# A change to a kernel

A Trainium2 kernel in Tile for eight cores. Each change is traced through the code before it is run; then its result is given, and at the end why.

## The reference

~~~python
import numpy as np
import jax
import jax.numpy as jnp
def _softmax(x, axis=-1):
    return jax.nn.softmax(x, axis=axis)
def _gelu(x):
    return jax.nn.gelu(x, approximate=True)
def _silu(x):
    return jax.nn.silu(x)
def _sigmoid(x):
    return jax.nn.sigmoid(x)
def _layernorm(x, axis=-1, eps=1e-05):
    m = jnp.mean(x, axis=axis, keepdims=True)
    v = jnp.var(x, axis=axis, keepdims=True)
    return (x - m) / jnp.sqrt(v + eps)
def _scatter_add(tgt, idx, src, axis=0):
    return tgt.at[idx].add(src)
def _segment_sum(src, seg, n):
    return jax.ops.segment_sum(src, seg, n)
kernel_name = 'mk_sandwich_d1_jaxref_r8_2447eb'
def setup_float32(seed: int=0):
    np.random.seed(seed)
    _w = jnp.asarray
    def _L0_attn_setup():
        import jax, jax.numpy as jnp
        import numpy as np
        EMBED_DIM = 256
        N_HEADS = 16
        HEAD_DIM = EMBED_DIM // N_HEADS
        B, T = (2, 256)
        def rope(x, pos):
            half = HEAD_DIM // 2
            freqs = 10000.0 ** (-jnp.arange(half, dtype=jnp.float32) / half)
            theta = pos[:, None].astype(jnp.float32) * freqs[None, :]
            sin = jnp.sin(theta)[None, None, :, :]
            cos = jnp.cos(theta)[None, None, :, :]
            x1 = x[..., 0::2]
            x2 = x[..., 1::2]
            return jnp.concatenate([x1 * cos - x2 * sin, x1 * sin + x2 * cos], axis=-1)
        key = jax.random.key(0)
        k1, k2, k3, k4, k5 = jax.random.split(key, 5)
        bound_qkv = 1.0 / np.sqrt(EMBED_DIM)
        return {'x': jax.random.normal(k1, (B, T, EMBED_DIM), dtype=jnp.float32), 'w_qkv': jax.random.uniform(k2, (3 * EMBED_DIM, EMBED_DIM), minval=-bound_qkv, maxval=bound_qkv), 'b_qkv': jax.random.uniform(k3, (3 * EMBED_DIM,), minval=-bound_qkv, maxval=bound_qkv), 'w_out': jax.random.uniform(k4, (EMBED_DIM, EMBED_DIM), minval=-bound_qkv, maxval=bound_qkv), 'b_out': jax.random.uniform(k5, (EMBED_DIM,), minval=-bound_qkv, maxval=bound_qkv)}
    _L0_attn_in = _L0_attn_setup()
    def _L0_ffn_setup():
        import jax, jax.numpy as jnp
        import numpy as np
        B, S, D, H = (4, 256, 256, 1024)
        def fwht(x):
            orig_shape = x.shape
            n = orig_shape[-1]
            x = x.reshape(-1, n)
            h = 1
            while h < n:
                xb = x.reshape(-1, n // (2 * h), 2, h)
                a = xb[:, :, 0, :]
                b = xb[:, :, 1, :]
                x = jnp.stack([a + b, a - b], axis=2).reshape(-1, n)
                h *= 2
            scale = jnp.asarray(1.0 / np.sqrt(n), dtype=x.dtype)
            return (x * scale).reshape(orig_shape)
        key = jax.random.key(0)
        kx, k1, k2, k3 = jax.random.split(key, 4)
        x = jax.random.normal(kx, (B, S, D), dtype=jnp.float32)
        W1 = jax.random.normal(k1, (H, D), dtype=jnp.float32) * (1.0 / np.sqrt(D))
        W2 = jax.random.normal(k2, (D, H), dtype=jnp.float32) * (1.0 / np.sqrt(H))
        W3 = jax.random.normal(k3, (H, D), dtype=jnp.float32) * (1.0 / np.sqrt(D))
        return {'x': x, 'W1': W1, 'W2': W2, 'W3': W3}
    _L0_ffn_in = _L0_ffn_setup()
    _d = {'L0_attn_x': _L0_attn_in['x'], 'L0_attn_w_qkv': _L0_attn_in['w_qkv'], 'L0_attn_b_qkv': _L0_attn_in['b_qkv'], 'L0_attn_w_out': _L0_attn_in['w_out'], 'L0_attn_b_out': _L0_attn_in['b_out'], 'L0_ffn_W1': _L0_ffn_in['W1'], 'L0_ffn_W2': _L0_ffn_in['W2'], 'L0_ffn_W3': _L0_ffn_in['W3']}
    _x0 = _d['L0_attn_x']
    _d['L0_attn_x'] = jax.random.normal(jax.random.fold_in(jax.random.key(0), 1), (4, 512, 256), dtype=_x0.dtype)
    del _x0
    return _d
def reference_float32(L0_attn_x, L0_attn_w_qkv, L0_attn_b_qkv, L0_attn_w_out, L0_attn_b_out, L0_ffn_W1, L0_ffn_W2, L0_ffn_W3):
    def _L0_attn_ref(x, w_qkv, b_qkv, w_out, b_out):
        import jax, jax.numpy as jnp
        import numpy as np
        EMBED_DIM = 256
        N_HEADS = 16
        HEAD_DIM = EMBED_DIM // N_HEADS
        B, T = (2, 256)
        def rope(x, pos):
            half = HEAD_DIM // 2
            freqs = 10000.0 ** (-jnp.arange(half, dtype=jnp.float32) / half)
            theta = pos[:, None].astype(jnp.float32) * freqs[None, :]
            sin = jnp.sin(theta)[None, None, :, :]
            cos = jnp.cos(theta)[None, None, :, :]
            x1 = x[..., 0::2]
            x2 = x[..., 1::2]
            return jnp.concatenate([x1 * cos - x2 * sin, x1 * sin + x2 * cos], axis=-1)
        Bn, Tn, D = x.shape
        qkv = x @ w_qkv.T + b_qkv
        q, k, v = jnp.split(qkv, 3, axis=-1)
        def reshape(t):
            return t.reshape(Bn, Tn, N_HEADS, HEAD_DIM).transpose(0, 2, 1, 3)
        q, k, v = map(reshape, (q, k, v))
        pos = jnp.arange(Tn)
        q = rope(q, pos)
        k = rope(k, pos)
        scale = HEAD_DIM ** (-0.5)
        attn = jnp.einsum('bhqd,bhkd->bhqk', q, k) * scale
        causal = jnp.triu(jnp.ones((Tn, Tn), dtype=bool), k=1)
        attn = jnp.where(causal[None, None], -jnp.inf, attn)
        attn = jax.nn.softmax(attn, axis=-1)
        out = jnp.einsum('bhqk,bhkd->bhqd', attn, v)
        out = out.transpose(0, 2, 1, 3).reshape(Bn, Tn, D)
        return out @ w_out.T + b_out
    def _L0_ffn_ref(x, W1, W2, W3):
        import jax, jax.numpy as jnp
        import numpy as np
        B, S, D, H = (4, 256, 256, 1024)
        def fwht(x):
            orig_shape = x.shape
            n = orig_shape[-1]
            x = x.reshape(-1, n)
            h = 1
            while h < n:
                xb = x.reshape(-1, n // (2 * h), 2, h)
                a = xb[:, :, 0, :]
                b = xb[:, :, 1, :]
                x = jnp.stack([a + b, a - b], axis=2).reshape(-1, n)
                h *= 2
            scale = jnp.asarray(1.0 / np.sqrt(n), dtype=x.dtype)
            return (x * scale).reshape(orig_shape)
        up_gate = jnp.einsum('bsd,hd->bsh', x, W1)
        up_lin = jnp.einsum('bsd,hd->bsh', x, W3)
        hidden = jax.nn.silu(up_gate) * up_lin
        hidden = fwht(hidden)
        out = jnp.einsum('bsh,dh->bsd', hidden, W2)
        return out
    x = L0_attn_x
    x = x + _layernorm(_L0_attn_ref(_layernorm(x, axis=-1), L0_attn_w_qkv, L0_attn_b_qkv, L0_attn_w_out, L0_attn_b_out), axis=-1)
    x = x + _layernorm(_L0_ffn_ref(_layernorm(x, axis=-1), L0_ffn_W1, L0_ffn_W2, L0_ffn_W3), axis=-1)
    return x
_drawn_inputs = setup_float32
def setup_float32(seed=0):
    import zlib
    import numpy as np
    out = dict(_drawn_inputs(seed))
    spreads = {}
    factors = {}
    for name, (base, spread) in spreads.items():
        noise = np.random.default_rng([zlib.crc32(name.encode()), seed]).standard_normal(out[name].shape)
        drawn = base * np.exp(spread * noise) if base else spread * noise
        out[name] = jnp.asarray(drawn.astype(out[name].dtype))
    for name, factor in factors.items():
        out[name] = (out[name] * factor).astype(out[name].dtype)
    return out
def setup_inputs():
    return {k: jnp.asarray(v).astype(jnp.bfloat16) for k, v in setup_float32(0).items()}
def reference(**inputs):
    out = reference_float32(**{k: v.astype(jnp.float32) for k, v in inputs.items()})
    return jax.tree.map(lambda v: v.astype(jnp.bfloat16), out)
~~~

## The kernel

This version passes the check below.

~~~python
from contextlib import ExitStack
import numpy as np
import ml_dtypes
import concourse.bass as bass
import concourse.tile as tile
from concourse import mybir
from concourse.replica_groups import (
    PhysicalAddress,
    get_dma_mask_from_physical,
    logical_to_physical_core_id,
)
BF = mybir.dt.bfloat16
F32 = mybir.dt.float32
ACT = mybir.ActivationFunctionType
ALU = mybir.AluOpType
NP_BF = ml_dtypes.bfloat16
EPS = 1e-5
def input_shard_spec():
    return {
        "L0_attn_x": (("core_a", "core_b"), None, None),
        "L0_ffn_W1": (("core_a", "core_b", "hbm"), None),
        "L0_ffn_W2": (("core_a", "core_b", "hbm"), None),
        "L0_ffn_W3": (("core_a", "core_b", "hbm"), None),
    }
C_ID, C_R, C_H, C_ONE, C_I32 = 0, 128, 256, 384, 448
N_CA = 448 + 8 * 256
B_MASK, B_SEL, B_CS = 0, 128, 192
N_CB = 192 + 1024
def _had(n):
    had = np.array([[1.0]])
    while had.shape[0] < n:
        had = np.block([[had, had], [had, -had]])
    return had
def _const_a():
    a = np.zeros((128, N_CA), np.float32)
    a[:, C_ID:C_ID + 128] = np.eye(128)
    for i in range(64):
        a[2 * i + 1, C_R + 2 * i] = -1.0
        a[2 * i, C_R + 2 * i + 1] = 1.0
    a[:, C_H:C_H + 128] = _had(128) / 32.0
    a[:, C_ONE:C_ONE + 16] = 1.0
    a[:, C_ONE + 48:C_ONE + 64] = 1.0
    h8 = _had(8)
    for s in range(8):
        for o in range(8):
            a[:32, C_I32 + s * 256 + o * 32:C_I32 + s * 256 + (o + 1) * 32] = h8[o, s] * np.eye(32)
    return a.astype(NP_BF)
def _rope(pos):
    freqs = 10000.0 ** (-np.arange(8, dtype=np.float64) / 8)
    th = freqs[(np.arange(128) % 16) // 2][:, None] * pos[None, :]
    return np.cos(th), np.sin(th)
def _const_cs():
    c, s = _rope(np.arange(512.0))
    return np.concatenate([c, s], axis=1).astype(NP_BF)
def _const_b():
    out = np.zeros((2, 128, N_CB), np.float32)
    for p in range(2):
        c, s_ = _rope(2.0 * np.arange(256) + p)
        odd = (np.arange(128) // 16) % 2
        for T in range(2):
            for v in range(2):
                for s, tab in enumerate((c, s_)):
                    o = B_CS + T * 512 + v * 256 + s * 128
                    out[p, :, o:o + 128] = tab[:, T * 128:(T + 1) * 128] * (odd == v)[:, None]
        m = np.arange(128)[:, None] <= 2 * np.arange(64)[None, :] + p
        out[p, :, B_MASK:B_MASK + 64] = m
        out[p, :, B_MASK + 64:B_MASK + 128] = m
        for i in range(64):
            out[p, 2 * i + p, B_SEL + i] = 1.0
    return out.astype(NP_BF)
def _const_m():
    out = np.zeros((2, 128, 1040), np.float32)
    for p in range(2):
        out[p, :, 1024:] = np.arange(128)[:, None] // 32 == (np.arange(16)[None, :] % 8) // 2
        for T in range(2):
            out[p, :, T * 512:(T + 1) * 512] = np.where(np.arange(512)[None, :] <= 256 * T + 2 * np.arange(128)[:, None] + p, 0.0, -1e30)
    return out
def kernel(tc, ins, outs):
    nc = tc.nc
    x, wqkv, bqkv = ins["L0_attn_x"], ins["L0_attn_w_qkv"], ins["L0_attn_b_qkv"]
    wout, bout = ins["L0_attn_w_out"], ins["L0_attn_b_out"]
    w1, w2, w3 = ins["L0_ffn_W1"], ins["L0_ffn_W2"], ins["L0_ffn_W3"]
    out = outs[0]
    ca_d = nc.inline_tensor(_const_a(), name="const_a")
    cs_d = nc.inline_tensor(_const_cs(), name="const_cs")
    cb_d = nc.inline_tensor(_const_b(), name="const_b")
    cm_d = nc.inline_tensor(_const_m(), name="const_m")
    GROUPS = [list(range(8))]
    E = mybir.EngineType
    ALL = {E.PE, E.Activation, E.DVE, E.Pool, E.SP}
    with ExitStack() as st:
        sb = st.enter_context(tc.sbuf_pool(name="sb", bufs=1))
        wk = st.enter_context(tc.sbuf_pool(name="wk", bufs=2))
        ps = st.enter_context(tc.psum_pool(name="ps", bufs=1))
        manual = ExitStack()
        manual.enter_context(tc.manual_schedule(engines=ALL))
        def psS(dt=F32, shape=(128, 2, 512)):
            return ps.tile(list(shape), dt, name="psS", tag="S", bufs=2)
        def psB(dt=F32, shape=(128, 512)):
            return ps.tile(list(shape), dt, name="psB", tag="B", bufs=4)
        xk = sb.tile([128, 4, 256], BF, name="xk")
        xs = x[0, :, :].rearrange("(t p) d -> p t d", p=128)
        ca = sb.tile([128, C_I32], BF, name="ca")
        ca8 = sb.tile([32, 2048], BF, name="ca8")
        cb = sb.tile([128, N_CB], BF, name="cb")
        cs = sb.tile([128, 2, 512], BF, name="cs")
        brow = sb.tile([128, 512], BF, name="brow")
        bqk = sb.tile([128, 512], BF, name="bqk")
        bcol = sb.tile([128, 2], BF, name="bcol")
        w13 = sb.tile([128, 2, 256], BF, name="w13")
        w2c = sb.tile([32, 1024], BF, name="w2c")
        wo = sb.tile([128, 2, 256], BF, name="wo")
        borow = sb.tile([1, 256], BF, name="borow")
        xr = sb.tile([128, 2, 256], BF, name="xr")
        csv = cs_d[:, :].rearrange("p (s t) -> p s t", s=2)
        wqv = wqkv[:, :].rearrange("(two g f) d -> f g two d", f=128, g=2)
        wq = sb.tile([128, 2, 2, 256], BF, name="wq")
        wv = sb.tile([128, 2, 256], BF, name="wv")
        nc.gpsimd.memset(brow[:], 0.0)
        nc.gpsimd.memset(bqk[:], 0.0)
        nc.sync.dma_start(out=xk[:, 0:2, :], in_=xs[:, 0:2, :])
        nc.scalar.dma_start(out=ca[:, 0:256], in_=ca_d[:, 0:256])
        nc.scalar.dma_start(out=wq[:, 0, :, :], in_=wqv[:, 0, 0:2, :])
        nc.scalar.dma_start(out=wq[:, 1, :, :], in_=wqv[:, 1, 0:2, :])
        nc.scalar.preload_act_table_set("natural_log_exp_and_others")
        pid = nc.sync.partition_id()
        par = pid % 2
        cbp = cb_d[bass.ds(par, 1), :, :].rearrange("o p c -> (o p) c")
        nc.sync.dma_start(out=cb[:, 0:B_CS + 512], in_=cbp[:, 0:B_CS + 512])
        nc.sync.dma_start(out=brow[0:1, :], in_=bqkv[0:512].rearrange("(o f) -> o f", o=1))
        nc.sync.dma_start(out=cs[:, :, 0:256], in_=csv[:, :, 0:256])
        nc.sync.dma_start(out=xk[:, 2:4, :], in_=xs[:, 2:4, :])
        nc.sync.dma_start(out=w13[:, 0, :], in_=w1[:, :])
        nc.sync.dma_start(out=w13[:, 1, :], in_=w3[:, :])
        nc.sync.dma_start(out=w2c[:], in_=w2[:, :])
        nc.sync.dma_start(out=ca8[:], in_=ca_d[0:32, C_I32:])
        nc.sync.dma_start(out=wv[:], in_=wqkv[512:768, :].rearrange("(r f) d -> f r d", f=128))
        nc.sync.dma_start(out=ca[:, 256:C_I32], in_=ca_d[:, 256:C_I32])
        nc.sync.dma_start(out=cs[:, :, 256:512], in_=csv[:, :, 256:512])
        nc.sync.dma_start(out=cb[:, B_CS + 512:], in_=cbp[:, B_CS + 512:])
        nc.sync.dma_start(out=wo[:], in_=wout[:, :].rearrange("(r f) d -> f r d", f=128))
        nc.sync.dma_start(out=borow[:], in_=bout[:].rearrange("(o f) -> o f", o=1))
        cm = sb.tile([128, 1040], F32, name="cm")
        with nc.allow_non_contiguous_dma(reason="small bias columns"):
            nc.sync.dma_start(out=bcol[:], in_=bqkv[512:768].rearrange("(r f) -> f r", f=128))
        nc.sync.dma_start(
            out=xr[:],
            in_=x[0, :, :].rearrange("(T q two) d -> q T two d", T=2, q=128, two=2)[:, :, bass.ds(par, 1), :].rearrange("q T o d -> q T (o d)"),
        )
        nc.sync.dma_start(out=cm[:], in_=cm_d[bass.ds(par, 1), :, :].rearrange("o p c -> (o p) c"))
        ident = ca[:, C_ID:C_ID + 128]
        warm = sb.tile([128, 512], BF, name="warm")
        nc.vector.memset(warm[:], 0.0)
        onerow = sb.tile([128, 256], BF, name="onerow")
        nc.vector.memset(onerow[:], 1.0)
        eps_t = sb.tile([128, 1], F32, name="eps_t")
        nc.vector.memset(eps_t[:], EPS)
        vp = sb.tile([128, 4, 16, 32], BF, name="vp")
        nc.gpsimd.memset(vp[:], 0.0)
        mhalf = sb.tile([128, 2], F32, name="mhalf")
        nc.gpsimd.memset(mhalf[:], -0.5)
        def warm_pe(n, p=None):
            p = psB() if p is None else p
            for _ in range(n):
                nc.tensor.matmul(p[:], warm[:, 0:128], warm[:], start=True, stop=True)
        def warm_s(n, cnt):
            for i in range(cnt):
                nc.tensor.matmul(pS[n][:, i % 2, 448:512], warm[:, 0:128], warm[:, 0:64], start=True, stop=True)
        def ln_rstd(mv, n, name):
            rs = wk.tile([128, n], F32, name="rs_" + name)
            nc.gpsimd.tensor_scalar(rs[:], mv[:, :, 1], EPS, None, ALU.add)
            nc.gpsimd.tensor_tensor(rs[:], rs[:], mhalf[:, 0:n], ALU.pow)
            return rs
        def ln_bn(src_list, name, between=lambda: None):
            n = len(src_list)
            stt = wk.tile([128, n, 6], F32, name="bst_" + name)
            mv = wk.tile([128, n, 2], F32, name="mv_" + name)
            for i, s in enumerate(src_list):
                nc.vector.bn_stats(stt[:, i, :], s)
            between()
            for i in range(n):
                nc.vector.bn_aggr(mv[:, i, :], stt[:, i, :])
            return mv
        def ln_rstd_act(mv, n, name):
            lnv = wk.tile([128, n], F32, name="lnv_" + name)
            nc.scalar.activation(lnv[:], mv[:, :, 1], ACT.Ln, bias=eps_t[:])
            rs = wk.tile([128, n], F32, name="rs_" + name)
            nc.scalar.activation(rs[:], lnv[:], ACT.Exp, scale=-0.5)
            return rs
        wT = sb.tile([128, 2, 2, 2, 256], BF, name="wT")
        def prep_wqk_mm(g):
            pw = psS(F32, (128, 2, 2, 256))
            for k in range(2):
                for w in range(2):
                    nc.tensor.matmul(pw[:, k, w, :], wq[:, g, w, k * 128:(k + 1) * 128], ca[:, C_ID:C_ID + 256], start=True, stop=True)
            return pw
        wvT = sb.tile([128, 2, 256], BF, name="wvT")
        def prep_bias():
            pr = lambda ap, o: ap.rearrange("p (f two) -> p f two", two=2)[:, :, o]
            nc.gpsimd.tensor_scalar(pr(bqk[0:1, :], 0), pr(brow[0:1, :], 1), -1.0, None, ALU.mult)
            nc.gpsimd.tensor_copy(pr(bqk[0:1, :], 1), pr(brow[0:1, :], 0))
        def brw(s, r):
            return (brow, bqk)[s][:, r * 128:(r + 1) * 128]
        xT = sb.tile([128, 2, 4, 192], BF, name="xT")
        idsel = cb[:, B_SEL:B_SEL + 64]
        def front_xh(T, mv, rs):
            xh = wk.tile([128, 2, 256], BF, name="xh", tag="xh")
            for i in range(2):
                nc.vector.tensor_scalar(xh[:, i, :], xk[:, 2 * T + i, :], mv[:, i, 0:1], rs[:, i:i + 1], ALU.subtract, ALU.mult)
            return xh
        def front_xT_mm(xh, i, p):
            for k in range(2):
                nc.tensor.matmul(p[:, k, 0:128], xh[:, i, k * 128:(k + 1) * 128], ident, start=True, stop=True)
                nc.tensor.matmul(p[:, k, 128:192], xh[:, i, k * 128:(k + 1) * 128], idsel, start=True, stop=True)
            return p
        kT = sb.tile([128, 2, 512], BF, name="kT")
        qT = sb.tile([128, 2, 2, 256], BF, name="qT")
        csO = [cb[:, B_CS + T * 512:B_CS + (T + 1) * 512].rearrange("p (v s t) -> p v s t", v=2, s=2) for T in range(2)]
        def q_mm(T, g, p):
            for s in range(2):
                nc.tensor.matmul(p[:, s, :], brw(s, g), onerow[:, 0:128], start=True, stop=False)
                for k in range(2):
                    nc.tensor.matmul(p[:, s, :], wT[:, g, k, 0, s * 128:(s + 1) * 128], xT[:, k, 2 * T:2 * T + 2, 128:192], start=False, stop=(k == 1))
            return p
        def q_rope1(T, g, p):
            tq = wk.tile([128, 2, 2, 128], BF, name="tq", tag="tq")
            nc.vector.tensor_tensor(tq[:], p[:].unsqueeze(1).to_broadcast([128, 2, 2, 128]), csO[T], ALU.mult)
            return tq
        def q_rope2(T, g, tq, eng):
            eng.tensor_tensor(qT[:, g, :, T * 128:(T + 1) * 128], tq[:, :, 0, :], tq[:, :, 1, :], ALU.add)
        def k_mm(T, g, p):
            for s in range(2):
                nc.tensor.matmul(p[:, s, :], brw(s, 2 + g), onerow[:], start=True, stop=False)
                for k in range(2):
                    nc.tensor.matmul(p[:, s, :], wT[:, g, k, 1, s * 128:(s + 1) * 128], xT[:, k, 2 * T:2 * T + 2, 0:128], start=False, stop=(k == 1))
            return p
        def k_rope1(T, g, p):
            tk = wk.tile([128, 2, 256], BF, name="tk", tag="tk")
            nc.vector.tensor_tensor(tk[:], p[:], cs[:, :, T * 256:(T + 1) * 256], ALU.mult)
            return tk
        def k_rope2(T, g, tk, eng):
            eng.tensor_tensor(kT[:, g, T * 256:(T + 1) * 256], tk[:, 0, :], tk[:, 1, :], ALU.add)
        def v_mm(T, p):
            for i in range(2):
                for k in range(2):
                    nc.tensor.matmul(p[:, i, :], xT[:, k, 2 * T + i, 0:128], wvT[:, k, :], start=(k == 0), stop=(k == 1))
            return p
        def v_copy(T, p):
            for v in range(2):
                nc.scalar.copy(
                    vp[:, 2 * T:2 * T + 2, :, :].rearrange("p t (h v) c -> p t h v c", v=2)[:, :, :, v, 16 * v:16 * v + 16],
                    p[:].rearrange("p t (h v c) -> p t h v c", v=2, c=16)[:, :, :, v, :],
                )
        mask2 = cb[:, B_MASK:B_MASK + 128]
        aT = sb.tile([128, 2, 256], BF, name="aT")
        onesv = [ca[:, C_ONE:C_ONE + 32], ca[:, C_ONE + 32:C_ONE + 64]]
        BLK = (
            ((1, 64, 64, 0), (0, 0, 128, 64)),
            ((0, 128, 128, 0), (1, 128, 128, 128), (3, 192, 64, 256), (2, 128, 128, 320)),
        )
        PVO = ((0, 1), (0, 1, 2, 3))
        def scores(T, g, v, pS, ip, base):
            for kt, q0, n, off in BLK[T]:
                for ii in range(2):
                    i = 2 * ip + ii
                    sl = slice(32 * i, 32 * i + 32)
                    nc.tensor.matmul(pS[:, ii, base + off:base + off + n], kT[sl, g, kt * 128:(kt + 1) * 128], qT[sl, g, v, q0:q0 + n], start=True, stop=True, tile_position=(32 * i, 0))
        def pv(T, g, v, po, pl, ips, pts, base, first, last, ws=(0, 1)):
            blks = {b[0]: b for b in BLK[T]}
            for kt in PVO[T]:
                _, q0, n, off = blks[kt]
                qs = slice(q0 - 128 * T, q0 - 128 * T + n)
                for w in ws:
                    for ip, p in zip(ips, pts):
                        for ii in range(2):
                            i = 2 * ip + ii
                            sl = slice(32 * i, 32 * i + 32)
                            h = g * 8 + 2 * i + v
                            f, l = first and kt == PVO[T][0], last and kt == PVO[T][-1]
                            lhs = (vp[:, kt, h, :], onesv[v])[w]
                            nc.tensor.matmul((po, pl)[w][sl, qs], lhs, p[:, ii, base + off:base + off + n], start=f, stop=l, tile_position=(0, 32 * i))
        rls = {}
        LIM = 40.0
        okt = sb.tile([128, 8, 128], BF, name="okt")
        nok = [0]
        def s_check(lnl, n, eng=nc.gpsimd):
            for op, lim in ((ALU.is_ge, -LIM), (ALU.is_le, LIM)):
                eng.tensor_scalar(okt[:, nok[0]:nok[0] + n, :], lnl[:], lim, None, op)
                nok[0] += n
        flag = sb.tile([1, 1], mybir.dt.int32, name="flag")
        okc = sb.tile([128, 1], BF, name="okc")
        pc = []
        def flag_bank():
            pc.append(psB(F32, (128, 512)))
        def s_flag1():
            for i in range(8):
                nc.tensor.matmul(pc[0][:, 0:1], okt[:, i, :], onerow[:, 0:1], start=(i == 0), stop=(i == 7))
        def warm_f(cnt):
            for i in range(cnt):
                nc.tensor.matmul(pc[0][:], warm[:, 0:128], warm[:], start=True, stop=True)
        def s_flag2():
            nc.vector.tensor_scalar(okc[:], pc[0][:, 0:1], 1024.0, None, ALU.is_equal)
        def s_flag3():
            nc.tensor.matmul(pc[0][0:1, 1:2], okc[:], onerow[:, 0:1], start=True, stop=True)
        def s_flag4():
            nc.vector.tensor_scalar(flag[:], pc[0][0:1, 1:2], 128.0, None, ALU.not_equal)
        def s_load(engines):
            return nc.values_load(flag[:], engines=engines, skip_runtime_bounds_check_because="the value only chooses a branch")
        def accs(T, w, g0, g1):
            if T == 0:
                if 0 not in acc:
                    acc[0] = psB(F32, (128, 2, 2, 128))
                return acc[0][:, "ol".index(w), g0:g1, :]
            if w not in acc:
                acc[w] = psB(F32, (128, 2, 128))
            return acc[w][:, g0:g1, :]
        def acc1(T, w, g):
            return accs(T, w, g, g + 1).rearrange("p o c -> p (o c)")
        def norm_l(T, g0, g1):
            n = g1 - g0
            lnl = wk.tile([128, n, 128], F32, name="lnl", tag="lnl")
            nc.scalar.activation(lnl[:], accs(T, "l", g0, g1), ACT.Ln)
            rl = rls[T, g0] = wk.tile([128, n, 128], F32, name="rl", tag="rl")
            nc.scalar.activation(rl[:], lnl[:], ACT.Exp, scale=-1.0)
            return lnl, n
        def norm_a(T, g0, g1):
            nc.vector.tensor_tensor(aT[:, g0:g1, T * 128:(T + 1) * 128], accs(T, "o", g0, g1), rls[T, g0][:], ALU.mult)
        STEPS = [(0, g, None, ip) for g in range(2) for ip in range(2)] + [(1, g, v, ip) for g in range(2) for v in range(2) for ip in range(2)]
        pS, pt, acc = {}, {}, {}
        def s_mm(n):
            T, g, v, ip = STEPS[n]
            pS[n] = psS()
            if T == 0:
                for v in range(2):
                    scores(0, g, v, pS[n], ip, 192 * v)
            else:
                scores(1, g, v, pS[n], ip, 0)
                warm_s(n, 2 if n > 8 else 0)
        def s_exp(n):
            T, g, v, ip = STEPS[n]
            w = 384 if T == 0 else 448
            p = pt[n] = wk.tile([128, 2, w], BF, name=f"pt{T}", tag=f"pt{T}", bufs=4 + 4 * T)
            nc.scalar.activation(p[:], pS[n][:, :, 0:w], ACT.Exp, scale=0.25)
        def s_mask(n, eng):
            T, g, v, ip = STEPS[n]
            p = pt[n]
            if T == 0:
                m = p[:].rearrange("p i (v c) -> p (i v) c", v=2)[:, :, 0:128]
                eng.tensor_tensor(m, m, mask2.unsqueeze(1).to_broadcast([128, 4, 128]), ALU.mult)
            else:
                eng.tensor_tensor(p[:, :, 256:384], p[:, :, 256:384], mask2.unsqueeze(1).to_broadcast([128, 2, 128]), ALU.mult)
        def s_pv1(n):
            T, g, v, ip = STEPS[n]
            po, pl = (acc1(T, w, g) for w in "ol")
            pv(1, g, v, po, pl, [ip], [pt[n]], 0, v == 0, v == 1)
        def s_pv2(n):
            T, g, v, ip = STEPS[n]
            po, pl = (acc1(T, w, g) for w in "ol")
            two = [pt[n - 1], pt[n]]
            if T == 0:
                for w in range(2):
                    for v in range(2):
                        pv(0, g, v, po, pl, [0, 1], two, 192 * v, v == 0, v == 1, (w,))
            else:
                pv(1, g, v, po, pl, [0, 1], two, 0, v == 0, v == 1)
        mine = sb.tile([128, 512], BF, name="mine")
        mine2 = sb.tile([128, 256], BF, name="mine2")
        every = sb.tile([128, 8, 512], BF, name="every")
        every2 = sb.tile([128, 8, 256], BF, name="every2")
        def prep_tr():
            p = psB(BF, (128, 1024))
            for k in range(2):
                for w in range(2):
                    c = k * 256 + w * 128
                    nc.tensor.transpose(p[:, c:c + 128], w13[:, w, k * 128:(k + 1) * 128], ident)
            for k in range(2):
                for r in range(2):
                    c = 512 + k * 256 + r * 128
                    nc.tensor.transpose(p[:, c:c + 128], wv[:, r, k * 128:(k + 1) * 128], ident)
            return p
        def prep_w2(pu, lo, hi):
            for s in range(lo, hi):
                nc.tensor.matmul(pu[:, 0, :], w2c[:, s * 128:(s + 1) * 128], ca8[:, s * 256:(s + 1) * 256], start=(s == 0), stop=(s == 7))
        def prep_w2b(u2, pu):
            nc.tensor.matmul(pu[:, 1, :], ca[:, C_H:C_H + 128], u2[:], start=True, stop=True)
        share = {}
        def share_start():
            share["st"] = ExitStack()
            cc = share["cc"] = share["st"].enter_context(tc.collective(replica_groups=GROUPS, shared_outs=[every[:], every2[:]], sems=2))
            share["inc"] = cc.remote_dma_broadcast_einops(every[:], mine[:], remote_sem=cc.sems[0], repeat="R p f -> S p R f")
        def share_second():
            cc = share["cc"]
            share["inc2"] = cc.remote_dma_broadcast_einops(every2[:], mine2[:], remote_sem=cc.sems[1], repeat="R p f -> S p R f")
        def share_wait():
            cc = share["cc"]
            cc.wait_inc(cc.sems[0], share["inc"], acquire=[every[:]])
        def share_wait2():
            cc = share["cc"]
            cc.wait_inc(cc.sems[1], share["inc2"], acquire=[every2[:]])
            share["st"].close()
        woT = sb.tile([128, 2, 256], BF, name="woT")
        brow2 = sb.tile([1, 256], BF, name="brow2")
        def prep_wo():
            p = psB(BF, (128, 2, 256))
            for k in range(2):
                for r in range(2):
                    nc.tensor.transpose(p[:, k, r * 128:(r + 1) * 128], wo[:, r, k * 128:(k + 1) * 128], ident)
            return p
        def prep_bo():
            pb = psB(F32, (1, 256))
            for k in range(2):
                nc.tensor.matmul(pb[:], bcol[:, k:k + 1], woT[:, k, :], start=(k == 0), stop=(k == 1))
            return pb
        x1 = sb.tile([128, 2, 256], F32, name="x1")
        fin = sb.tile([128, 2, 256], BF, name="fin")
        xmv = sb.tile([128, 2, 2], F32, name="xmv")
        vxe = sb.tile([128, 2], F32, name="vxe")
        xrc = sb.tile([128, 2, 256], F32, name="xrc")
        def res_bn():
            stt = wk.tile([128, 2, 6], F32, name="bst_x")
            for T in range(2):
                nc.vector.bn_stats(stt[:, T, :], xr[:, T, :])
            for T in range(2):
                nc.vector.bn_aggr(xmv[:, T, :], stt[:, T, :])
        def res_c():
            nc.gpsimd.tensor_scalar(vxe[:], xmv[:, :, 1], EPS, None, ALU.add)
            for T in range(2):
                nc.gpsimd.tensor_scalar(xrc[:, T, :], xr[:, T, :], xmv[:, T, 0:1], 2.0 / 256, ALU.subtract, ALU.mult)
        class Chain:
            def __init__(c, T):
                c.T = T
                c.pd = None
                c.zT = sb.tile([128, 2, 128], BF, name=f"zT{T}")
                c.hid = sb.tile([128, 8, 128], BF, name=f"hid{T}")
            def rstd(c, mv, name):
                name = f"{name}{c.T}"
                return ln_rstd_act(mv, 1, name) if name == "l41" else ln_rstd(mv, 1, name)
            def a_mm0(c):
                c.py = psB(F32, (128, 256))
                nc.tensor.matmul(c.py[:], onerow[0:1, 0:128], brow2[:], start=True, stop=False)
            def a_mm(c):
                sl = slice(c.T * 128, (c.T + 1) * 128)
                for k in range(2):
                    nc.tensor.matmul(c.py[:], aT[:, k, sl], woT[:, k, :], start=False, stop=(k == 1))
            def a_bn(c, *between):
                between = list(between) + [lambda: None] * 5
                u = c.u = wk.tile([128, 6], F32, name="u", tag="u")
                c.mv = ln_bn([c.py[:]], f"l2{c.T}", between[0])
                between[1]()
                nc.vector.tensor_scalar(u[:, 0:1], c.mv[:, 0, 1:2], EPS, None, ALU.add)
                c.rs = wk.tile([128, 1], F32, name="rs2", tag="rs2")
                nc.gpsimd.tensor_tensor(c.rs[:], u[:, 0:1], mhalf[:, 0:1], ALU.pow)
                between[2]()
                nc.vector.reciprocal(u[:, 1:2], u[:, 0:1])
                between[3]()
                nc.vector.tensor_scalar(u[:, 2:3], u[:, 1:2], c.mv[:, 0, 1:2], vxe[:, c.T:c.T + 1], ALU.mult, ALU.add)
                between[4]()
            def a_cov(c):
                scr = wk.tile([128, 256], F32, name="scr", tag="scr")
                nc.vector.scalar_tensor_tensor(scr[:], c.py[:], 1.0, xrc[:, c.T, :], ALU.mult, ALU.mult, accum_out=c.u[:, 3:4])
            def a_yc(c):
                c.yc = wk.tile([128, 256], F32, name="yc", tag="yc")
                nc.vector.tensor_scalar(c.yc[:], c.py[:], c.mv[:, 0, 0:1], None, ALU.subtract)
            def b_x(c):
                nc.vector.scalar_tensor_tensor(x1[:, c.T, :], c.yc[:], c.rs[:], xr[:, c.T, :], ALU.mult, ALU.add)
            def b_rs(c):
                u = c.u
                nc.vector.tensor_scalar(u[:, 4:5], c.rs[:], u[:, 3:4], u[:, 2:3], ALU.mult, ALU.add)
                c.rs3 = wk.tile([128, 1], F32, name="rs3", tag="rs3")
                nc.gpsimd.tensor_tensor(c.rs3[:], u[:, 4:5], mhalf[:, 0:1], ALU.pow)
            def c_z(c):
                c.z = wk.tile([128, 256], BF, name="z", tag="z")
                nc.vector.tensor_scalar(c.z[:], x1[:, c.T, :], xmv[:, c.T, 0:1], c.rs3[:], ALU.subtract, ALU.mult)
            def c_t(c):
                c.c_t1()
                c.c_t2()
            def c_t1(c):
                pz = c.pz = psB(BF, (128, 2, 128))
                for k in range(2):
                    nc.tensor.transpose(pz[:, k, :], c.z[:, k * 128:(k + 1) * 128], ident)
            def c_t2(c):
                nc.vector.tensor_copy(c.zT[:], c.pz[:])
                c.pg, c.sg = {}, {}
            def f_mm(c, jp, spare=True):
                pg = psS(F32, (128, 2, 2, 256))[:, :, :, 0:128] if spare and jp < 2 - c.T else psB(F32, (128, 2, 2, 128))
                c.pg[jp] = pg
                for w in range(2):
                    for jj in range(2):
                        for k in range(2):
                            o = k * 256 + w * 128
                            nc.tensor.matmul(pg[:, w, jj, :], every[:, 2 * jp + jj, o:o + 128], c.zT[:, k, :], start=(k == 0), stop=(k == 1))
                c.sg[jp] = wk.tile([128, 2, 128], BF, name="sg", tag="sg", bufs=4)
                nc.scalar.activation(c.sg[jp][:], pg[:, 0, :, :], ACT.Silu)
            def f_mul(c, jp):
                nc.vector.tensor_tensor(c.hid[:, 2 * jp:2 * jp + 2, :], c.pg[jp][:, 1, :, :], c.sg[jp][:], ALU.mult)
            def d_mm(c, lo=0, hi=8):
                if c.pd is None:
                    c.pd = psB(F32, (128, 256))[:] if c.T else psS(F32, (128, 4, 256))[:, 0, :]
                for j in range(lo, hi):
                    nc.tensor.matmul(c.pd, c.hid[:, j, :], every2[:, :, j * 32:(j + 1) * 32], start=(j == 0), stop=(j == 7))
            def d_bn(c):
                c.mv = ln_bn([c.pd], f"l4{c.T}")
                c.rs = c.rstd(c.mv, "l4")
                c.yc = wk.tile([128, 256], F32, name="yc", tag="yc")
                nc.vector.tensor_scalar(c.yc[:], c.pd, c.mv[:, 0, 0:1], None, ALU.subtract)
            def e(c):
                nc.vector.scalar_tensor_tensor(fin[:, c.T, :], c.yc[:], c.rs[:], x1[:, c.T, :], ALU.mult, ALU.add)
        def exact():
            att = sb.tile([128, 512], BF, name="att")
            qf = sb.tile([128, 128], BF, name="qf")
            sf = sb.tile([128, 512], F32, name="sf")
            ef = sb.tile([128, 512], F32, name="ef")
            eb = sb.tile([128, 512], BF, name="eb")
            eT = sb.tile([128, 4, 128], BF, name="eT")
            mx = sb.tile([128, 4], F32, name="mx")
            qv = qT[:].rearrange("p g v t -> p (g v) t")
            vv = vp[:].rearrange("p t h c -> p t (h c)")
            with tc.For_i(0, 32) as th:
                T, h = th // 16, th % 16
                g, v = h // 8, h % 2
                nc.vector.tensor_scalar(qf[:], qv[:, bass.ds(g * 2 + v, 1), bass.ds(T * 128, 128)].rearrange("p o t -> p (o t)"), cm[:, bass.ds(h + 1024, 1)], None, ALU.mult)
                pf = psB()
                nc.tensor.matmul(pf[:], qf[:], kT[:, bass.ds(g, 1), :].rearrange("p o t -> p (o t)"), start=True, stop=True)
                nc.vector.tensor_tensor(sf[:], pf[:], cm[:, bass.ds(T * 512, 512)], ALU.add)
                nc.vector.reduce_max(mx[:, 0:1], sf[:], axis=mybir.AxisListType.X)
                nc.vector.tensor_scalar(mx[:, 1:2], mx[:, 0:1], -0.25, None, ALU.mult)
                nc.scalar.activation(ef[:], sf[:], ACT.Exp, bias=mx[:, 1:2], scale=0.25)
                nc.vector.reduce_sum(mx[:, 2:3], ef[:], axis=mybir.AxisListType.X)
                nc.vector.reciprocal(mx[:, 3:4], mx[:, 2:3])
                nc.vector.tensor_scalar(eb[:], ef[:], mx[:, 3:4], None, ALU.mult)
                pe = psB(BF, (128, 4, 128))
                for kt in range(4):
                    nc.tensor.transpose(pe[:, kt, :], eb[:, kt * 128:(kt + 1) * 128], ident)
                nc.vector.tensor_copy(eT[:], pe[:])
                po = psB(F32, (128, 16))
                for kt in range(4):
                    nc.tensor.matmul(po[:], eT[:, kt, :], vv[:, kt, bass.ds(h * 32 + v * 16, 16)], start=(kt == 0), stop=(kt == 3))
                nc.vector.tensor_copy(att[:, bass.ds(T * 256 + h * 16, 16)], po[:])
            for T in range(2):
                pa = psB(BF, (128, 2, 128))
                for g in range(2):
                    nc.tensor.transpose(pa[:, g, :], att[:, T * 256 + g * 128:T * 256 + (g + 1) * 128], ident)
                nc.vector.tensor_copy(aT[:, :, T * 128:(T + 1) * 128], pa[:])
            for c in (c0, c1):
                c.a_mm0()
                c.a_mm()
                c.a_bn()
                c.a_cov()
                c.a_yc()
                c.b_rs()
                c.b_x()
                c.c_z()
                c.c_t()
            for jp in range(4):
                c0.f_mm(jp, False)
                c0.f_mul(jp)
        fin_all = sb.tile([128, 4, 2, 2, 256], BF, name="fin_all")
        ov = out[:, :, :].rearrange("b (T q two) d -> q b T two d", T=2, q=128, two=2)
        gather = ExitStack()
        def gather_start():
            return gather.enter_context(tc.collective(replica_groups=GROUPS, shared_outs=[fin_all[:]], sems=2))
        def send(T):
            for arm in tc.SwitchCoreId([E.Pool]):
                rank = arm.logical % 8
                node = arm.pa.node_id
                if rank:
                    dst = logical_to_physical_core_id(arm.logical - rank, node)
                    pa = PhysicalAddress.from_phys(dst, node_id=node)
                    cc.remote_dma(
                        fin_all[:, rank // 2, T, rank % 2, :],
                        fin[:, T, :],
                        remote_sem=cc.sems[T],
                        pid=pa.pnc,
                        routing_id=pa.rid,
                        dma_engine_mask=get_dma_mask_from_physical(arm.pa.phys, dst),
                    )
        def collect(T):
            for arm in tc.SwitchCoreId([E.Pool, E.SP, E.Activation] if T else [E.Pool, E.SP]):
                rank = arm.logical % 8
                node = arm.pa.node_id
                if rank == 0:
                    dst = logical_to_physical_core_id(arm.logical, node)
                    total = 0
                    for r in range(1, 8):
                        src = logical_to_physical_core_id(arm.logical + r, node)
                        total += bin(get_dma_mask_from_physical(src, dst)).count("1")
                    if T == 0:
                        cc.wait_entry_barrier(synchronizes=[fin_all[:]])
                    else:
                        nc.sync.dma_start(out=ov[:, 0, :, 0, :], in_=fin[:])
                    cc.wait_inc(cc.sems[T], total, acquire=[fin_all[:, :, T, :, :]])
                    nc.sync.dma_start(out=ov[:, 1:4, T, :, :].rearrange("q b p d -> q b (p d)"), in_=fin_all[:, 1:4, T, :, :].rearrange("q b p d -> q b (p d)"))
                    eng = nc.scalar if T else nc.sync
                    eng.dma_start(out=ov[:, 0, T, 1, :], in_=fin_all[:, 0, T, 1, :])
        V = nc.vector
        G = nc.gpsimd
        warm_pe(6)
        mv0 = ln_bn([xk[:, 0, :], xk[:, 1, :]], "l10")
        rs0 = ln_rstd_act(mv0, 2, "l10")
        pw0 = prep_wqk_mm(0)
        nc.scalar.copy(wT[:, 0, 0, :, :], pw0[:, 0, :, :])
        nc.scalar.copy(wT[:, 0, 1, :, :], pw0[:, 1, :, :])
        prep_bias()
        xh0 = front_xh(0, mv0, rs0)
        px0 = front_xT_mm(xh0, 0, psB(F32, (128, 2, 192)))
        px1 = front_xT_mm(xh0, 1, psB(F32, (128, 2, 192)))
        V.tensor_copy(xT[:, :, 0, :], px0[:])
        nc.scalar.copy(xT[:, :, 1, :], px1[:])
        pw1 = prep_wqk_mm(1)
        nc.scalar.copy(wT[:, 1, 0, :, :], pw1[:, 0, :, :])
        nc.scalar.copy(wT[:, 1, 1, :, :], pw1[:, 1, :, :])
        mv1 = ln_bn([xk[:, 2, :], xk[:, 3, :]], "l11")
        rs1 = ln_rstd(mv1, 2, "l11")
        pk = k_mm(0, 0, psB(F32, (128, 2, 256)))
        pq = q_mm(0, 0, psB(F32, (128, 2, 128)))
        ptr = prep_tr()
        nc.scalar.copy(mine[:], ptr[:, 0:512])
        share_start()
        nc.scalar.copy(wvT[:], ptr[:, 512:1024].rearrange("p (k f) -> p k f", k=2))
        tk = k_rope1(0, 0, pk)
        tq = q_rope1(0, 0, pq)
        k_rope2(0, 0, tk, V)
        q_rope2(0, 0, tq, V)
        pk1 = k_mm(0, 1, psB(F32, (128, 2, 256)))
        pq1 = q_mm(0, 1, psB(F32, (128, 2, 128)))
        xh1 = front_xh(1, mv1, rs1)
        s_mm(0)
        s_mm(1)
        warm_s(1, 6)
        tk1 = k_rope1(0, 1, pk1)
        tq1 = q_rope1(0, 1, pq1)
        s_exp(0)
        px2 = front_xT_mm(xh1, 0, psB(F32, (128, 2, 192)))
        px3 = front_xT_mm(xh1, 1, psB(F32, (128, 2, 192)))
        nc.scalar.copy(xT[:, :, 2, :], px2[:])
        nc.scalar.copy(xT[:, :, 3, :], px3[:])
        k_rope2(0, 1, tk1, V)
        q_rope2(0, 1, tq1, V)
        s_exp(1)
        pv0 = v_mm(0, psB(F32, (128, 2, 256)))
        pu = psB(F32, (128, 2, 256))
        prep_w2(pu, 0, 4)
        s_mask(0, V)
        s_mm(2)
        s_exp(2)
        pk = k_mm(1, 0, psB(F32, (128, 2, 256)))
        pq = q_mm(1, 0, psB(F32, (128, 2, 128)))
        s_mm(3)
        v_copy(0, pv0)
        s_mask(1, V)
        s_exp(3)
        pv1 = v_mm(1, psB(F32, (128, 2, 256)))
        pwo = prep_wo()
        prep_w2(pu, 4, 8)
        v_copy(1, pv1)
        tk = k_rope1(1, 0, pk)
        tq = q_rope1(1, 0, pq)
        k_rope2(1, 0, tk, V)
        q_rope2(1, 0, tq, V)
        s_mask(2, V)
        s_mask(3, V)
        V.tensor_copy(woT[:], pwo[:])
        u2 = wk.tile([128, 256], BF, name="u2", tag="u2", bufs=1)
        V.tensor_copy(u2[:], pu[:, 0, :])
        s_mm(4)
        s_exp(4)
        s_mm(5)
        pk1 = k_mm(1, 1, psB(F32, (128, 2, 256)))
        pq1 = q_mm(1, 1, psB(F32, (128, 2, 128)))
        s_exp(5)
        s_mask(4, G)
        s_mm(6)
        prep_w2b(u2, pu)
        tk1 = k_rope1(1, 1, pk1)
        tq1 = q_rope1(1, 1, pq1)
        k_rope2(1, 1, tk1, V)
        q_rope2(1, 1, tq1, V)
        s_exp(6)
        s_mask(5, G)
        s_mm(7)
        s_pv2(1)
        s_exp(7)
        V.tensor_copy(mine2[:], pu[:, 1, :])
        share_second()
        s_mask(6, V)
        s_mm(8)
        s_pv2(3)
        s_exp(8)
        lnl0 = norm_l(0, 0, 2)
        s_mask(7, V)
        s_pv2(5)
        res_bn()
        res_c()
        pb = prep_bo()
        V.tensor_tensor(brow2[:], pb[:], borow[:], ALU.add)
        s_mm(9)
        norm_a(0, 0, 2)
        s_exp(9)
        s_pv2(7)
        lnl1 = norm_l(1, 0, 1)
        s_mask(8, V)
        s_check(*lnl0, V)
        norm_a(1, 0, 1)
        c0, c1 = Chain(0), Chain(1)
        no = lambda: None
        def s_flag4_after():
            s_flag3()
            s_flag4()
        s_mm(10)
        c0.a_mm0()
        c0.a_mm()
        s_exp(10)
        s_mask(9, V)
        s_mm(11)
        s_pv2(9)
        s_exp(11)
        c0.a_bn(no, no, lambda: s_mask(10, V), no, lambda: s_mask(11, V))
        s_pv1(10)
        c0.a_cov()
        c0.b_rs()
        c0.a_yc()
        c0.b_x()
        s_pv1(11)
        lnl2 = norm_l(1, 1, 2)
        nc.scalar.preload_act_table_set("silu_and_others")
        c1.a_mm0()
        flag_bank()
        warm_f(3)
        norm_a(1, 1, 2)
        c0.c_z()
        s_check(*lnl1, V)
        s_check(*lnl2, V)
        c1.a_mm()
        c0.c_t1()
        s_flag1()
        c1.a_bn(c0.c_t2, s_flag2, c1.a_cov, s_flag4_after)
        c1.b_rs()
        c1.a_yc()
        share_wait()
        c0.f_mm(0)
        c1.b_x()
        c0.f_mm(1)
        c1.c_z()
        c0.f_mul(0)
        c0.f_mm(2)
        unsafe = s_load([E.PE, E.Activation, E.DVE, E.Pool, E.SP])
        c0.f_mm(3)
        share_wait2()
        c1.c_t1()
        c1.c_t2()
        c0.f_mul(1)
        c0.f_mul(2)
        c0.f_mul(3)
        manual.close()
        cc = gather_start()
        with tc.If(unsafe, preferred_fallthrough_block=True):
            exact()
        manual.enter_context(tc.manual_schedule(engines=ALL))
        c1.f_mm(0)
        c0.d_mm()
        c1.f_mm(1)
        c0.d_bn()
        c1.f_mm(2)
        c1.f_mul(0)
        c1.f_mm(3)
        nc.scalar.preload_act_table_set("natural_log_exp_and_others")
        c1.f_mul(1)
        c1.f_mul(2)
        c1.f_mul(3)
        c0.e()
        manual.close()
        send(0)
        collect(0)
        manual.enter_context(tc.manual_schedule(engines=ALL))
        c1.d_mm()
        c1.d_bn()
        c1.e()
        manual.close()
        send(1)
        collect(1)
        gather.close()
~~~

## The check

Each version is built for the chip and then run in the instruction-level simulator with its race detector on. The run must end, and the outputs must be finite and agree with the reference within bounds. A version can fail by a data race, a semaphore race, a deadlock, NaN or inf, wrong values, a read of memory that it has not written, or a refusal by the build. The simulator fills memory that was never written with NaN and refuses most reads of bytes that still belong to an earlier tile. Tile gives a tile its slot at its first write; tiles of one tag take their slots in the order in which the code first writes them, while other ready work may be reordered; a deadlock over slots is found when the kernel is built.

## Change 1, to the kernel above

~~~diff
--- before.py
+++ after.py
@@ -430,6 +430,8 @@
             def __init__(c, T):
                 c.T = T
                 c.pd = None
+                c.pg, c.sg = {}, {}
+                c.rs3 = sb.tile([128, 1], F32, name=f"rs3{T}")
                 c.zT = sb.tile([128, 2, 128], BF, name=f"zT{T}")
                 c.hid = sb.tile([128, 8, 128], BF, name=f"hid{T}")
             def rstd(c, mv, name):
@@ -453,8 +455,8 @@
                 between[2]()
                 nc.vector.reciprocal(u[:, 1:2], u[:, 0:1])
                 between[3]()
+                between[4]()
                 nc.vector.tensor_scalar(u[:, 2:3], u[:, 1:2], c.mv[:, 0, 1:2], vxe[:, c.T:c.T + 1], ALU.mult, ALU.add)
-                between[4]()
             def a_cov(c):
                 scr = wk.tile([128, 256], F32, name="scr", tag="scr")
                 nc.vector.scalar_tensor_tensor(scr[:], c.py[:], 1.0, xrc[:, c.T, :], ALU.mult, ALU.mult, accum_out=c.u[:, 3:4])
@@ -466,7 +468,6 @@
             def b_rs(c):
                 u = c.u
                 nc.vector.tensor_scalar(u[:, 4:5], c.rs[:], u[:, 3:4], u[:, 2:3], ALU.mult, ALU.add)
-                c.rs3 = wk.tile([128, 1], F32, name="rs3", tag="rs3")
                 nc.gpsimd.tensor_tensor(c.rs3[:], u[:, 4:5], mhalf[:, 0:1], ALU.pow)
             def c_z(c):
                 c.z = wk.tile([128, 256], BF, name="z", tag="z")
@@ -480,16 +481,16 @@
                     nc.tensor.transpose(pz[:, k, :], c.z[:, k * 128:(k + 1) * 128], ident)
             def c_t2(c):
                 nc.vector.tensor_copy(c.zT[:], c.pz[:])
-                c.pg, c.sg = {}, {}
-            def f_mm(c, jp, spare=True):
-                pg = psS(F32, (128, 2, 2, 256))[:, :, :, 0:128] if spare and jp < 2 - c.T else psB(F32, (128, 2, 2, 128))
-                c.pg[jp] = pg
+            def f_mm(c, jp):
+                if jp not in c.pg:
+                    c.pg[jp] = psS(F32, (128, 2, 2, 256))[:, :, :, 0:128] if jp < 2 - c.T else psB(F32, (128, 2, 2, 128))
+                    c.sg[jp] = wk.tile([128, 2, 128], BF, name="sg", tag="sg", bufs=4)
+                pg = c.pg[jp]
                 for w in range(2):
                     for jj in range(2):
                         for k in range(2):
                             o = k * 256 + w * 128
                             nc.tensor.matmul(pg[:, w, jj, :], every[:, 2 * jp + jj, o:o + 128], c.zT[:, k, :], start=(k == 0), stop=(k == 1))
-                c.sg[jp] = wk.tile([128, 2, 128], BF, name="sg", tag="sg", bufs=4)
                 nc.scalar.activation(c.sg[jp][:], pg[:, 0, :, :], ACT.Silu)
             def f_mul(c, jp):
                 nc.vector.tensor_tensor(c.hid[:, 2 * jp:2 * jp + 2, :], c.pg[jp][:, 1, :, :], c.sg[jp][:], ALU.mult)
@@ -549,11 +550,10 @@
                 c.a_yc()
                 c.b_rs()
                 c.b_x()
-                c.c_z()
-                c.c_t()
-            for jp in range(4):
-                c0.f_mm(jp, False)
-                c0.f_mul(jp)
+            c0.c_z()
+            c0.c_t()
+            for jp in range(2):
+                c0.f_mm(jp)
         fin_all = sb.tile([128, 4, 2, 2, 256], BF, name="fin_all")
         ov = out[:, :, :].rearrange("b (T q two) d -> q b T two d", T=2, q=128, two=2)
         gather = ExitStack()
@@ -700,7 +700,6 @@
         lnl1 = norm_l(1, 0, 1)
         s_mask(8, V)
         s_check(*lnl0, V)
-        norm_a(1, 0, 1)
         c0, c1 = Chain(0), Chain(1)
         no = lambda: None
         def s_flag4_after():
@@ -710,16 +709,15 @@
         c0.a_mm0()
         c0.a_mm()
         s_exp(10)
-        s_mask(9, V)
         s_mm(11)
+        s_exp(11)
+        c0.a_bn(lambda: s_mask(9, V), lambda: norm_a(1, 0, 1), lambda: s_mask(10, V), c0.a_cov, lambda: s_mask(11, V))
         s_pv2(9)
-        s_exp(11)
-        c0.a_bn(no, no, lambda: s_mask(10, V), no, lambda: s_mask(11, V))
         s_pv1(10)
-        c0.a_cov()
         c0.b_rs()
         c0.a_yc()
         c0.b_x()
+        s_check(*lnl1, V)
         s_pv1(11)
         lnl2 = norm_l(1, 1, 2)
         nc.scalar.preload_act_table_set("silu_and_others")
@@ -728,7 +726,6 @@
         warm_f(3)
         norm_a(1, 1, 2)
         c0.c_z()
-        s_check(*lnl1, V)
         s_check(*lnl2, V)
         c1.a_mm()
         c0.c_t1()
@@ -740,23 +737,23 @@
         c0.f_mm(0)
         c1.b_x()
         c0.f_mm(1)
-        c1.c_z()
-        c0.f_mul(0)
-        c0.f_mm(2)
+        share_wait2()
         unsafe = s_load([E.PE, E.Activation, E.DVE, E.Pool, E.SP])
-        c0.f_mm(3)
-        share_wait2()
-        c1.c_t1()
-        c1.c_t2()
-        c0.f_mul(1)
-        c0.f_mul(2)
-        c0.f_mul(3)
         manual.close()
         cc = gather_start()
         with tc.If(unsafe, preferred_fallthrough_block=True):
             exact()
         manual.enter_context(tc.manual_schedule(engines=ALL))
+        c1.c_z()
+        c0.f_mul(0)
+        c0.f_mm(2)
+        c1.c_t1()
+        c1.c_t2()
+        c0.f_mm(3)
+        c0.f_mul(1)
+        c0.f_mul(2)
         c1.f_mm(0)
+        c0.f_mul(3)
         c0.d_mm()
         c1.f_mm(1)
         c0.d_bn()
~~~

### Trace

1. The diff in order.
 - Chain init: `c.pg, c.sg = {}, {}`, plus an `sb` tile `rs3{T}` in place of the rotating `wk` tag `rs3`.
 - `a_bn`: `between[4]()` now precedes the write of `u[:, 2:3]`.
 - `b_rs` and `c_t2`: the `rs3` allocation and the dict reset are gone.
 - `f_mm`: PSUM and `sg` tiles are made only if `jp` is absent; the `spare` argument is gone.
 - `exact()`: `c_z`/`c_t` run for `c0` only, then `f_mm` 0 and 1 without `f_mul`.
 - Main: `norm_a(1, 0, 1)`, `s_mask(9)`, `c0.a_cov` move into `c0.a_bn`; `s_exp(11)` and `s_check(*lnl1, V)` move earlier; `s_pv2(9)` moves after `a_bn`.
 - Tail: `share_wait2` and `s_load` follow `c0.f_mm(1)`; `c1.c_z`, `c1.c_t*`, all `c0.f_mul` and `c0.f_mm(2)`, `(3)` move after the If.

2. `rs3`. Could it be read before it is written? `nc.gpsimd.tensor_tensor(c.rs3[:], ...)` in `b_rs` runs before the If for both chains, and `c_z` follows it each time. The taken branch rewrites the same tile through `b_rs`, so the later `c1.c_z` sees whichever value is current. With a rotating tile the name would have been rebound inside the branch; the fixed tile avoids that. Both operands of the pow are SBUF on Pool, which is legal. Space per partition hardly changes.

3. `a_bn` for `c0`. Between functions in order: mask 9, `norm_a(1,0,1)`, mask 10, `a_cov`, mask 11. Does `a_cov` find its operands? `c.u` is assigned first in `a_bn`, `c.py` was finished by `c0.a_mm()`, `xrc` came from `res_c()`. It writes `u[:, 3:4]`; the following `u[:, 2:3]` reads columns 1 and `mv`, so the columns are disjoint. `b_rs` reads columns 2 and 3 after both. For `c1` the four arguments occupy slots 0 to 3 and slot 4 is empty, so moving slot 4 changes nothing.

4. Attention order. STEPS 8 to 11 are T=1, g=1 with (v, ip) = (0,0), (0,1), (1,0), (1,1). `s_pv2(9)` reads `pt[8]`, `pt[9]`; mask 8 is earlier and mask 9 is now inside the preceding `a_bn`. `s_pv1(10)` and `s_pv1(11)` follow masks 10 and 11. `pt1` has 8 buffers for steps 4 to 11, so none is reused.

5. Accumulator bank. `s_pv2(9)` starts groups in g=1 columns of the banks whose g=0 half is finished. The Trainium skill's PSUM page says `first_mm` clears bits, not data, over the bank and quadrants written. Does `norm_a(1,0,1)` still read g=0 intact? Its columns keep their data, and no later g=0 matmul accumulates. It also still precedes `s_pv2(9)` in code, so the same-bank dependency tracked by Tile orders them. Its result `aT[:, 0:1, 128:256]` is first needed by `c1.a_mm`; `c0.a_mm` reads columns 0:128 only.

6. Cycle in this stretch? PE: `s_mm(10)`, `c0.a_mm`, `s_mm(11)`, `s_pv2(9)`, `s_pv1(10)`. ACT: exp 10, exp 11. DVE: `bn_stats`, mask 9, norm, mask 10, cov, mask 11. `s_mm(11)` needs the S slot of step 9, freed by exp 9. Mask 11 needs exp 11, which needs `s_mm(11)`, which is ahead of every PE instruction waiting on these masks. No edge points back.

7. Checks. `lnl` has two slots: lnl2 takes lnl0's slot, whose readers `s_check(*lnl0, V)` come earlier. Counts run 0–3, 4–5, 6–7, so all 8 columns of `okt` are written before `s_flag1`. `s_check(*lnl1, V)` still follows `norm_l(1, 0, 1)`.

8. Slots of B before the If. Live at `c1.a_mm0`: acc o, acc l, `c0.py`, then `c1.py`, four in all. `flag_bank` needs one freed: `c0.py` is released by `c0.a_yc`, which on DVE waits for nothing behind `warm_f`. `c0.pz` needs acc o or l, freed by `norm_a(1,1,2)` and `norm_l`, whose `s_pv1(11)` is ahead on PE. Both requests are met.

9. Across the If. Live tiles are `c0.pg[0]`, `pg[1]` in both S slots and `sg` 0, 1. Does `exact()` ask for an S slot? It uses `psB` only: `pf`, `pe`, `po`, `pa`, two `py`, one `pz`, each consumed before its successors need the place. Its `f_mm(0)`, `f_mm(1)` find `jp in c.pg`, so they rewrite the held tiles with `start=(k == 0)` from the new `zT`, and Silu rewrites `sg`. Jobs 2 and 3 run after the If for both paths, and `c1.c_z` reads `x1` and `rs3` afterwards. Every value dependent on attention is thus either rewritten in the branch or computed later: `x1`, `aT`, `rs3`, `c0.zT`, `pg`/`sg` 0 and 1. Python rebinding of `py`, `u`, `mv`, `rs`, `yc`, `z` reaches no later reader, since `d_bn` reassigns `mv`, `rs`, `yc`.

10. Slots after the If. S order: c0.pg0, c0.pg1, c1.pg0, c0.pd. `c1.f_mm(0)` needs `c0.f_mul(0)`, and `d_mm` needs the slot from `f_mul(1)`; both multiplies are ahead on DVE and depend on earlier Silu work. B order: c0.pg2, c1.pz, c0.pg3, c1.pg1, c1.pg2, c1.pg3, c1.pd. Four fit; c1.pg2 can take pz (freed by `c_t2`) and c1.pg3 a place from `f_mul(2)` or `(3)`. `sg`: c1's 0 to 3 replace c0's 0 to 3 after `f_mul` 0 to 3, all ahead of `d_bn` on DVE. `c0.d_bn` waits for `d_mm`, which PE reaches before `c1.f_mm(1)`. `c1.pd` comes after the `f_mul` calls of `c1`.

11. Exchange and flag. `share_wait` stays before the first read of `every`; `share_wait2` precedes `every2`'s first read in `d_mm`. Each core has issued `share_second` far earlier, so the earlier wait holds back no sender. `s_load` still follows `s_flag4`, inside `c1.a_bn`. `share["st"]` closes before `gather_start`, as the code order shows.

12. Activation tables: Silu calls before the If follow the silu preload. The branch uses Exp but ends with Silu in `f_mm`. The later log/exp preload stands after `c1.f_mm(3)`. Both paths reach the remaining Silu work with their set.

13. Weighing: no fault was found. The riskiest new access is `c0.f_mul(0)` reading `pg`/`sg` filled before the If and possibly again in it; `if jp not in c.pg` keeps one tile for both writers, and the tile's last reader holds its slot. The forecast is a pass.

Verdict before the run: it passes the check (chance of passing: 88 in 100).

### Result

The version passed the check.

## Why change 1 passed

A near version gave wrong values:

~~~text
AssertionError: relative error 3.394595e-02 > 2e-2
assert 0.033945945068738013 < 0.02
~~~

From that version to this one (the hunks that bear on the fault; 8 others are left out):

~~~diff
--- before.py
+++ after.py
@@ -712,7 +711,7 @@
         s_exp(10)
         s_mm(11)
-        s_pv2(9)
         s_exp(11)
         c0.a_bn(lambda: s_mask(9, V), lambda: norm_a(1, 0, 1), lambda: s_mask(10, V), c0.a_cov, lambda: s_mask(11, V))
+        s_pv2(9)
         s_pv1(10)
         c0.b_rs()
~~~

The easiest place to break is the second half of the attention, where `s_mask(9, V)` leaves its own line and becomes the first function passed to `c0.a_bn`. The mask multiplies `p[:, :, 256:384]` of `pt[9]` in place, and `s_pv2(9)` reads that tile as `pt[n]`. Here `s_pv2(9)` stands after `c0.a_bn(...)`, so the matmuls depend on the masked bytes.

The near version puts `s_pv2(9)` before that call. The dependencies Tile builds follow program order, so the read there comes first and the mask only has to wait for it. No race and no deadlock results. The future keys of the diagonal blocks (kt 3's 64 columns and the first 64 of kt 2) enter numerator and denominator of heads 12 and 14 for T = 1. That gives finite errors, matching "relative error 3.394595e-02 > 2e-2". The message names no line, but the hunk printed changes which values are read on the ordinary path. The rule comes from the code's order and Tile's tracking of it.

Steps 10 and 11 keep their order: masks 10 and 11 also run inside `a_bn`, and `s_pv1(10)` and `s_pv1(11)` follow it in both versions. In the kernel before the change, `s_mask(9, V)` stood ahead of `s_pv2(9)`.

On a chip. No chip run of this version is shown, and a pass in the simulator leaves that open.

The trace in hindsight. Step 4 decided it: "mask 9 is now inside the preceding `a_bn`". Recounted: eight `pt1` buffers for steps 4 to 11, eight `okt` columns, and four B tiles live at `c1.a_mm0`.

Step 13 ranks the `f_mul` reads across the If as the riskiest access, while the near version shows the mask order to be the fragile one.

Step 12 rests on table loads that the printed lines do not show for the taken branch. The pass settles the slot and deadlock doubts of steps 6, 8 and 10 for this build. No output shows whether the branch `exact()` ran, so the pass leaves step 9's reasoning on the values of the taken path unconfirmed.

To carry over. When an in-place mask is moved into a callback list of another helper, check that each reader of the masked tile is still issued after the call that now holds the mask. Tile keeps the written order of a read and a write but cannot tell that the order itself is wrong.
